# A change to a kernel

A Trainium2 kernel in raw Bass. Each change is traced through the code before it is run; then its result is given, and at the end why.

## The inputs

From the reference program:

~~~python
kernel_name = 'mk_gps_d1_gnn_r8_19b7ab'
~~~

The reference program's inputs, by name, type and shape:

~~~text
x: float32 [2500, 256]
src: int32 [42500]
dst: int32 [42500]
edge_attr_18: float32 [42500, 18]
edge_attr_256: float32 [42500, 256]
edge_attr_54: float32 [42500, 54]
L0_gnn_w_f1a: float32 [54, 64]
L0_gnn_w_f1b: float32 [64, 256]
L0_gnn_w_f2a: float32 [18, 64]
L0_gnn_w_f2b: float32 [64, 256]
L0_gnn_c1_wl: float32 [256, 256]
L0_gnn_c1_bl: float32 [256]
L0_gnn_c1_wr: float32 [256, 256]
L0_gnn_c2_wl: float32 [256, 256]
L0_gnn_c2_bl: float32 [256]
L0_gnn_c2_wr: float32 [256, 256]
L0_gnn_lin1_w: float32 [256, 256]
L0_gnn_lin1_b: float32 [256]
L0_gnn_lin2_w: float32 [256, 256]
L0_gnn_lin2_b: float32 [256]
L0_gnn_cat_w: float32 [512, 256]
L0_gnn_cat_b: float32 [256]
L0_gnn_gn_w: float32 [256]
L0_gnn_gn_b: float32 [256]
L0_gnn_gn_ms: float32 [256]
L0_mix_wq: float32 [256, 256]
L0_mix_bq: float32 [256]
L0_mix_wk: float32 [256, 256]
L0_mix_bk: float32 [256]
L0_mix_wv: float32 [256, 256]
L0_mix_bv: float32 [256]
L0_mix_wo: float32 [256, 256]
L0_mix_bo: float32 [256]
L0_ffn_W_gat: float32 [256, 16]
L0_ffn_att_src: float32 [4, 4]
L0_ffn_att_dst: float32 [4, 4]
L0_ffn_b_gat: float32 [16]
L0_ffn_ln_gamma: float32 [16]
L0_ffn_ln_beta: float32 [16]
L0_ffn_W1: float32 [4, 256, 512]
L0_ffn_b1: float32 [4, 512]
L0_ffn_W2: float32 [4, 512, 256]
L0_ffn_b2: float32 [4, 256]
L0_ffn_edge_index: int32 [2, 131072]
~~~

## The kernel

This version passes the check below. Parts that the changes do not touch are left out, as marked.

~~~python
from contextlib import ExitStack
import numpy as np
import concourse.bass as bass
from concourse import mybir
ALU = mybir.AluOpType
ACT = mybir.ActivationFunctionType
F32 = mybir.dt.float32
BF16 = mybir.dt.bfloat16
I32 = mybir.dt.int32
F22 = mybir.dt.float32r
AX = mybir.AxisListType.X
RMAX = bass.bass_isa.ReduceOp.max
P = 128
N = 2500
C = 256
NB = 125
T = N // NB
NW = 500
NC = N // NW
BW = NW // NB
E1 = 42500
CT = 7
CH = P * CT
NCH = 48
WIN = 64
NWIN = NCH
LAST = -(-(E1 - (NCH - 1) * CH) // CT)
DEPTH = 3
KV = 4
FT = 4
IDX = 6
AHEAD = 2
MIXER = 8 * NC
FOLDS = 5
BY_POOL = (1,)
BY_SCALAR = (0, 2, 3)
BY_VECTOR = (4,)
AFFINE = (3, 4)
KV_LAG = 3
E2 = 131072
EC = E2 // P
HEADS, NEXP = 4, 4
HE = HEADS * NEXP
TS = HE + HEADS
TD = 2 * HEADS
G = 8
ROUNDS = 12
LEAD = 3
STEPS = NC * (NEXP - 1)
DW = 500
DH = N // DW
QUADS = (6, 5, 6, 5)
SAFE = 16.0
SORT_BLOCKS = (0, 5, 5, 5, 0)
SORTED = sum(SORT_BLOCKS)
EVEN = 72
TAIL = 8 * SORTED - EVEN
KCAP = EC + 4 * G
LOWER = 32
UPPER = -(-N // LOWER)
RCOLS = 4 * sum(QUADS)
CCOLS = RCOLS * ROUNDS
HID = 512
HM = HID // P
HALF = NW // 2
MAGIC = 12582912.0
EPS = 1e-5
class Steps:
    def __init__(self, eng, sem):
        self.eng, self.sem, self.base, self.k = eng, sem, 0, 0
    def did(self, ins):
        ins.then_inc(self.sem, 1)
        self.k += 1
    def settle(self):
        self.eng.wait_ge(self.sem, self.base + self.k)
    def then(self, ins):
        self.did(ins)
        self.settle()
    def restart(self, base):
        self.base, self.k = base, 0
def build(nc, x, src, dst, ea54, ea256, edges, wf1aT, wf1b, wlrT, lin, catw, vecs,
          wkv, bkv, wq, wo, wgat, atts, attd, bgat, lng, lnb,
          w1, b1, w2, b2, out):
    with ExitStack() as ctx:
        def sb(name, shape, dt=F32):
            return ctx.enter_context(nc.sbuf_tensor(name, shape, dt))
        def sem(name):
            return ctx.enter_context(nc.semaphore(name))
        psum = ctx.enter_context(nc.psum_tensor("psum", [P, 8, 512], F32))
        bank = [psum[:, i, :] for i in range(8)]
        xn_rows_d = nc.dram_tensor("xn_rows", [N, C], F32).ap()
        source_rows_d = nc.dram_tensor("source_rows", [N, TS], F32).ap()
        dest_rows_d = nc.dram_tensor("dest_rows", [N, TD], F32).ap()
        tails_d = nc.dram_tensor("tails", [2 * P, TAIL], F32).ap()
        counts_d = nc.dram_tensor("counts", [UPPER, LOWER], F32).ap()
        segment_maxima_d = nc.dram_tensor("segment_maxima", [N, HEADS], F32).ap()
# ... lines 97 to 112 left out
        NCOL = 14
# ... lines 114 to 121 left out
        celli = sb("celli", [P, 8], I32)
# ... lines 123 to 133 left out
        kbuf = shared[:, 0:KCAP]
# ... lines 135 to 144 left out
        TU = 2 * DH * TS + DW
        values = [parts[:, TU * i:TU * i + 2 * DH * TS].rearrange("p (k d v) -> p k d v", k=2, d=DH) for i in range(2)]
        digit = [parts[:, TU * i + 2 * DH * TS:TU * i + TU] for i in range(2)]
        LOW = 20608
        low = sb("low", [P, LOW])
        HIGH = 13440
        high = sb("high", [P, HIGH])
        def cut(buf, off, *shape, dt=None):
            n = int(np.prod(shape))
            v = buf[:, off:off + n]
            if dt is not None:
                v = v.bitcast(dt)
                if dt == BF16:
                    shape = shape[:-1] + (shape[-1] * 2,)
            if len(shape) == 1:
                return v
            names = "abcd"[:len(shape)]
            return v.rearrange(f"p ({' '.join(names)}) -> p {' '.join(names)}",
                               **{c: s for c, s in zip(names[1:], shape[1:])})
        HTW = N + WIN
# ... lines 165 to 189 left out
        Y = cut(low, 0, T, NEXP, C)
# ... lines 191 to 206 left out
        HT = cut(high, o, 2, N)
        o += T * C
        L = cut(high, o, 4, NW); o += 4 * NW
        KEYS = HIGH - EC
# ... lines 211 to 216 left out
        tab = cut(high, o, T, 24); o += T * 24
        td = cut(high, o, T, TD); o += T * TD
        b2b = cut(high, o, NEXP * C); o += NEXP * C
        key_int = cut(high, o, G, dt=I32); o += G
        dest_int = cut(high, o, G, dt=I32); o += G
        index = [cut(high, o + 2 * G * i, 2, G, dt=I32) for i in range(2)]; o += 4 * G
        digits = [cut(high, o + 2 * G * i, 2, G) for i in range(2)]; o += 4 * G
        lower_digit = cut(high, o, G); o += G
        sources = [cut(high, o + G * TS * i, G, TS) for i in range(2)]; o += 2 * G * TS
        dests = [cut(high, o + G * TD * i, G, TD) for i in range(2)]; o += 2 * G * TD
# ... lines 227 to 234 left out
        wg = cut(high, o, 2, 24); o += 48
        attb = cut(high, o, 2 * HE); o += 2 * HE
        logit_ends = cut(high, o, 16); o += 16
        logit_ends_all = cut(high, o, 16); o += 16
        GATS = o
        assert GATS <= KEYS
        o = 4096
        ssrc = cut(high, o, EC, dt=I32); o += EC
        sdst = cut(high, o, EC, dt=I32); o += EC
        sidx = cut(high, o, 1, dt=I32); o += 1
        sdf = cut(high, o, 1); o += 1
        srow = cut(high, o, TS); o += TS
        srel = cut(high, o, HEADS); o += HEADS
        segment_max = cut(high, o, T, HEADS); o += T * HEADS
        o = 4096
        hid = cut(high, o, HM, NW); o += HM * NW
        upper_hot = [cut(high, o + i * 12 * UPPER, 6, UPPER, 2, dt=BF16) for i in range(2)]; o += 24 * UPPER
        lower_hot = [cut(high, o + i * 12 * LOWER, 6, LOWER, 2, dt=BF16) for i in range(2)]; o += 24 * LOWER
        assert o <= 4096 + T * C, o
        o = GATS
        zeros = cut(high, o, DW); o += DW
        assert o <= HIGH, o
        o = 0
        agg = cut(high, o, T, TS); o += T * TS
        f1 = cut(high, o, T, HE); o += T * HE
        f2 = cut(high, o, T, HE); o += T * HE
        vsum = cut(high, o, DW); o += DW
        node_counts = cut(high, o, T); o += T
        scores = cut(high, o, T, 4); o += T * 4
# ... lines 264 to 269 left out
        def col(i, mm):
            return cols[:, 2 * i + mm:2 * i + mm + 1]
# ... lines 272 to 277 left out
        vector_steps_second_half = sem("vector_steps_second_half")
        waits_passed = sem("waits_passed")
        scalar_steps = sem("scalar_steps")
        folds_multiplied = sem("folds_multiplied")
# ... lines 282 to 351 left out
        logits_reduced = sem("logits_reduced")
        tables_ready = sem("tables_ready")
        tails_sorted = sem("tails_sorted")
        tails_stored = sem("tails_stored")
        tails_loaded = sem("tails_loaded")
        rounds_counted = sem("rounds_counted")
        tables_stored = sem("tables_stored")
        span_compared = sem("span_compared")
        slow_edges_loaded = sem("slow_edges_loaded")
        slow_vector_steps = sem("slow_vector_steps")
        slow_sources_ready = sem("slow_sources_ready")
        slow_sources_gathered = sem("slow_sources_gathered")
        slow_maxima_by_partition = sem("slow_maxima_by_partition")
# ... lines 365 to 367 left out
        last_source_loaded = sem("last_source_loaded")
        round_indices_ready = sem("round_indices_ready")
        round_gathered = [sem(f"round_gathered{i}") for i in range(2)]
        logits_ready = sem("logits_ready")
        exponents_ready = sem("exponents_ready")
# ... lines 373 to 399 left out
        ROWS = (slice(0, 112), slice(112, NB))
        def normalised(eng, g):
            if g in BY_POOL:
                eng.wait_ge(rows_normalised_by_pool, BW * (BY_POOL.index(g) + 1))
            elif g in BY_SCALAR:
                eng.wait_ge(rows_normalised_by_scalar, BW * (BY_SCALAR.index(g) + 1))
            else:
                eng.wait_ge(rows_normalised, BW * (BY_VECTOR.index(g) + 1))
        def over(v, *shape):
            return v.unsqueeze(len(shape) - 1).broadcast_to(shape)
        @block.sync
        def _(sp):
# ... lines 412 to 463 left out
            for i in range(2):
                sp.dma_start(tails_d[P * i:P * i + P, :], kbuf[:, EVEN:EVEN + TAIL]).then_inc(tails_stored, 16)
            sp.wait_ge(tails_stored, 32)
            skewed = bass.AP(tails_d.tensor, 0, [[TAIL, P], [2 * TAIL + 1, TAIL]])
            sp.dma_start(tail, skewed, allow_slow_non_contiguous=True).then_inc(tails_loaded, 16)
            sp.wait_ge(cat_taken, 2 * NC + 2)
            sp.dma_start(wg[:, :, 0:HE], wgat.rearrange("(k p) n -> p k n", p=P)).then_inc(gat_vectors_loaded, 16)
            sp.dma_start(attb[:, 0:HE], atts.partition_broadcast(P)).then_inc(gat_vectors_loaded, 16)
            sp.dma_start(attb[:, HE:2 * HE], attd.partition_broadcast(P)).then_inc(gat_vectors_loaded, 16)
            for i, v in enumerate((bgat, lng, lnb)):
                sp.dma_start(bgb[:, HE * i:HE * i + HE], v.partition_broadcast(P)).then_inc(gat_vectors_loaded, 16)
            sp.dma_start(b2b, b2.rearrange("e c -> (e c)").partition_broadcast(P)).then_inc(gat_vectors_loaded, 16)
            sp.wait_ge(tables_ready, 1)
            for b in ROWS:
                sp.dma_start(source_rows_d.rearrange("(t p) c -> p t c", p=NB)[b], tab[b, :, 0:TS]).then_inc(tables_stored, 16)
            sp.wait_ge(span_compared, 1)
            wide = sp.value_load(celli[0:1, 3:4], min_val=0, max_val=1)
            with sp.If(wide):
                sp.dma_start(ssrc, edges[0].rearrange("(p c) -> p c", p=P)).then_inc(slow_edges_loaded, 16)
                sp.dma_start(sdst, edges[1].rearrange("(p c) -> p c", p=P)).then_inc(slow_edges_loaded, 16)
                sp.wait_ge(slow_maxima_reduced, 1)
                sp.dma_start(segment_maxima_d.rearrange("n h -> (n h)").unsqueeze(0), max_reduced[0:1, :]).then_inc(slow_maxima_stored, 16)
                sp.wait_ge(slow_maxima_stored, 16)
                sp.dma_start(segment_max[0:NB], segment_maxima_d.rearrange("(t p) h -> p t h", p=NB)).then_inc(slow_maxima_loaded, 16)
            sp.wait_ge(tables_ready, 2)
            for b in ROWS:
                sp.dma_start(dest_rows_d.rearrange("(t p) c -> p t c", p=NB)[b], td[b]).then_inc(tables_stored, 16)
            sp.wait_ge(tables_stored, 64)
            sp.dma_start(last[:, 0:TS], source_rows_d[N - 1, :].partition_broadcast(P)).then_inc(last_source_loaded, 16)
            for e in range(2, NEXP):
                sp.wait_ge(expert_multiplied, 1 + NC * (e - 1))
                sp.dma_start(W1s[e % 2], w1[e].rearrange("(k p) n -> p k n", p=P)).then_inc(expert_weights_loaded[e % 2], 16)
                sp.dma_start(W2s[e % 2], w2[e].rearrange("(k p) n -> p k n", p=P)).then_inc(expert_weights_loaded[e % 2], 16)
            sp.wait_ge(counts_taken, 1)
# ... lines 498 to 507 left out
        def _(pool):
# ... lines 509 to 525 left out
            with pool.Fori(0, npass) as p:
                def gather(i, j, rows):
                    pool.wait_ge(indices_loaded[j], (p * (NCH // IDX) + i) * 16 + 16)
                    for h, tiles in enumerate((range(0, 4), range(4, CT))):
                        pool.wait_ge(messages_summed, p * (2 * NCH) + i * (2 * IDX) + (2 * j + h + 1))
                        pool.sem_inc(waits_passed, 1)
                        for t in tiles:
                            pool.indirect_dma_start(
                                gath[j % DEPTH][0:rows, t, :], None, xn_rows_d,
                                bass.IndirectOffsetOnAxis(ap=srci[0:rows, j, t:t + 1], axis=0)
                            ).then_inc(sources_gathered[j % DEPTH][h], 16)
# ... lines 537 to 552 left out
                for mm in range(2):
                    v = HT[:, mm, NW * g:NW * g + NW]
                    pool.tensor_scalar(v, v, col(CA, mm), col(CBB, mm),
                                       ALU.mult, ALU.add).then_inc(graphnorm_applied_by_pool, 1)
            pool.wait_ge(logits_reduced, 1)
            pool.partition_all_reduce(logit_ends_all[:, 0:9], logit_ends[:, 0:9], P, RMAX).then_inc(reduced_over_partitions, 1)
            pool.wait_ge(span_compared, 1)
            wide = pool.value_load(celli[0:1, 3:4], min_val=0, max_val=1)
            with pool.If(wide):
                pool.wait_ge(tables_stored, 32)
                with pool.Fori(0, EC) as c:
                    pool.wait_ge(slow_sources_ready, c + 1)
                    pool.sem_inc(waits_passed, 1)
                    pool.indirect_dma_start(srow, None, source_rows_d,
                                            bass.IndirectOffsetOnAxis(ap=sidx, axis=0)).then_inc(slow_sources_gathered, 16)
                pool.wait_ge(slow_maxima_by_partition, 1)
                pool.partition_all_reduce(max_reduced, max_table_flat, P, RMAX).then_inc(slow_maxima_reduced, 1)
            pool.wait_ge(tables_stored, 64)
            pool.wait_ge(rounds_counted, 1)
            rem = pool.value_load(celli[0:1, 2:3], min_val=1, max_val=(EC - G * ROUNDS) // G + 1)
            def gathers(r, b):
                pool.wait_ge(round_indices_ready, r + 1)
                pool.sem_inc(waits_passed, 1)
                for t in range(G):
                    pool.indirect_dma_start(sources[b][:, t, :], None, source_rows_d,
                                            bass.IndirectOffsetOnAxis(ap=index[b][:, 0, t:t + 1], axis=0)).then_inc(round_gathered[b], 16)
                    pool.indirect_dma_start(dests[b][:, t, :], None, dest_rows_d,
                                            bass.IndirectOffsetOnAxis(ap=index[b][:, 1, t:t + 1], axis=0)).then_inc(round_gathered[b], 16)
            for r in range(ROUNDS):
                gathers(r, r % 2)
            with pool.Fori(0, rem) as r:
                gathers(r + ROUNDS, ROUNDS % 2)
            with pool.Fori(0, NC - 1) as n:
                for h in range(2):
                    pool.wait_ge(last_expert_taken, n * 2 + (h + 1))
                    v = Y[0:NB, bass.ds(n * BW + 2 * h, 2), NEXP - 1, :]
                    pool.tensor_tensor(v, v, b2b[0:NB, C * (NEXP - 1):].unsqueeze(1).broadcast_to((NB, 2, C)),
                                       ALU.add).then_inc(last_expert_biased, 1)
        @block.tensor
        def _(pe):
            pe.wait_ge(constants_made, 1)
            def turn_rows(rows, g, used, banks):
                for k in range(2):
                    u = used + 2 * g + k
                    if 2 * g + k >= len(banks):
                        pe.wait_ge(transposes_copied, u - len(banks) + 1)
                    for b in range(BW):
                        ins = pe.transpose(banks[(2 * g + k) % len(banks)][:, NB * b:NB * b + NB],
                                           rows[0:NB, BW * g + b, P * k:P * k + P], ident[0:NB, 0:NB])
                    ins.then_inc(rows_transposed, 1)
            def turn_group(g):
                normalised(pe, g)
                turn_rows(rows_n, g, 0, bank[0:4])
            turn_group(0)
            pe.wait_ge(weights_loaded[0], 16 * 2)
            def kv_sum(t):
                pe.wait_ge(k_feature_ready, t + 1)
                for c in range(2):
                    ins = pe.matmul(bank[6 + c][:, 0:C], rows_n[0:NB, t, P * c:P * c + P], kexp[0:NB, t % KV, :],
                                    start=(t == 0), stop=(t == T - 1))
                ins.then_inc(kv_summed, 1)
# ... lines 614 to 642 left out
            def fold(p, w):
                if w:
                    pe.wait_ge(folds_copied, p * 4 + w)
                else:
                    pe.wait_ge(key_sums_taken, 2)
                    pe.wait_ge(mix_taken, p * (2 * NC) + 2)
                for mm in range(2):
                    for k in range(2):
                        ins = pe.matmul(bank[7][:, C * mm:C * mm + C], wlr[w][k][:, P * mm:P * mm + P],
                                        linw[:, w // 2, k, :], start=(k == 0), stop=(k == 1))
                ins.then_inc(folds_multiplied, 1)
            def fold_biases(p):
                pe.wait_ge(folds_copied, p * 4 + 4)
                for b in range(2):
                    for mm in range(2):
                        for k in range(2):
                            ins = pe.matmul(bank[7][:, 2 * b + mm:1 + 2 * b + mm], linw[:, b, k, P * mm:P * mm + P],
                                            col(CBL1 + b, k), start=(k == 0), stop=(k == 1))
                ins.then_inc(biases_multiplied, 1)
# ... lines 662 to 690 left out
            def job(p, c):
                if c < FOLDS - 1:
                    fold(p, c)
                elif c == FOLDS - 1:
                    fold_biases(p)
                elif c < FOLDS + MIXER:
                    mixer(p, c - FOLDS)
# ... lines 698 to 701 left out
            def filters(q, use, j, h):
                if h == 0:
                    pe.wait_ge(features_loaded[j % 2], use * 32 + 32)
                pe.wait_ge(messages_ready, q * 2 + (h + 1))
                for t, r, slot in (((0, 0, 0), (2, 64, 0), (1, 0, 1), (3, 64, 1)),
                                   ((4, 0, 3), (5, 64, 2), (6, 64, 3)))[h]:
                    s = t + h
                    ins = pe.matmul(bank[2 + s // 2][:, C * (s % 2):C * (s % 2) + C],
                                    feat[j % 2][r:r + 54, slot, :], wf[r:r + 54, :], start=True, stop=True)
                ins.then_inc(filters_multiplied, 1)
            def sums(q, j, h):
                if h == 0:
                    pe.wait_ge(window_copied, q + 1)
                    pe.wait_ge(windows_selected, q + 1)
                pe.wait_ge(messages_ready, q * 2 + (h + 3))
                for t in (range(0, 4), range(4, CT))[h]:
                    g = slice(WIN * (t % 2), WIN * (t % 2) + WIN)
                    ins = pe.matmul(bank[j % 2][g, :], sel[j % 2][:, t, :], msgs[j % DEPTH][:, t, :],
                                    start=(t < 2), stop=(t >= CT - 2), skip_group_check=True)
                ins.then_inc(messages_summed, 1)
            def turn_window(v, w):
                pe.wait_ge(window_copied, v + 3)
                pe.wait_ge(window_added, v + 2)
                for f in range(4):
                    ins = pe.matmul(bank[6][:, WIN * f:WIN * f + WIN], wsum[w % 2][:, P * f:P * f + P], both[:, :],
                                    start=True, stop=True)
                ins.then_inc(window_transposed, 1)
# ... lines 729 to 740 left out
            with pe.Fori(0, NC) as n:
# ... lines 742 to 746 left out
                pe.wait_ge(window_added, npass * NWIN + 2)
                pe.sem_inc(waits_passed, 1)
                for u in range(4):
                    for k in range(2):
# ... lines 751 to 761 left out
            def turn_back(g):
                if g in AFFINE:
                    pe.wait_ge(graphnorm_applied_by_pool, 2 * (AFFINE.index(g) + 1))
                else:
                    pe.wait_ge(graphnorm_applied, g + 1)
                for t in range(BW * g, BW * g + BW):
                    if t >= 4:
                        pe.wait_ge(sum_rows_ready, t - 3)
                    for k in range(2):
                        ins = pe.transpose(bank[t % 4][0:NB, P * k:P * k + P], HT[:, k, NB * t:NB * t + NB],
                                           ident[:, :])
                    ins.then_inc(sum_transposed, 1)
            def table(g):
                pe.wait_ge(transposes_copied, 2 * NC + 2 * g + 2)
                for t in range(BW * g, BW * g + BW):
                    for k in range(2):
                        ins = pe.matmul(bank[4][0:NB, 24 * t:24 * t + 24], xT[:, k, NB * t:NB * t + NB], wg[:, k, :],
                                        start=(k == 0), stop=(k == 1))
                return ins
# ... lines 781 to 795 left out
            def tile_sums(r, i):
                pe.wait_ge(outer_ready, r * G + (i + 1))
                for k in range(2):
                    ins = pe.matmul(bank[6][0:DH * TS, 0:DW], values[i % 2][:, k].rearrange("p d v -> p (d v)"),
                                    digit[i % 2], start=False, stop=True, skip_group_check=True)
                ins.then_inc(outer_summed, 1)
            def quarter(r, k):
                pe.wait_ge(counts_ready, r * 4 + (k + 1))
                for t in range(QUADS[k]):
                    ins = pe.matmul(bank[7][:, 0:4 * UPPER], lower_hot[k % 2][:, t].rearrange("p a s -> p (a s)"),
                                    upper_hot[k % 2][:, t].rearrange("p a s -> p (a s)"),
                                    start=False, stop=True, skip_group_check=True)
                ins.then_inc(counts_summed, 1)
                tile_sums(r, 2 * k)
                tile_sums(r, 2 * k + 1)
            def hidden(e, n, r, part):
                for mm in part:
                    pe.wait_ge(hidden_ready, r * HM + (mm + 1))
                    for k in range(2):
                        ins = pe.matmul(bank[mm][:, 0:NW], W1s[e % 2][:, k, P * mm:P * mm + P],
                                        xT[:, k, bass.ds(n * NW, NW)], start=(k == 0), stop=(k == 1))
                    ins.then_inc(hidden_multiplied, 1)
            def results(e, r, part):
                for k in part:
                    pe.wait_ge(hidden_ready, r * HM + (k + 5))
                    for b in range(BW):
                        ins = pe.matmul(bank[4 + b // 2][0:NB, C * (b % 2):C * (b % 2) + C], hid[:, k, NB * b:NB * b + NB],
                                        W2s[e % 2][:, k, :], start=(k == 0 and b % 2 == 0), stop=(k == HM - 1),
                                        skip_group_check=True)
                    if k == HM - 1:
                        ins.then_inc(expert_multiplied, 1)
# ... lines 827 to 839 left out
                    quarter(r - LEAD, 2)
                results(e, r, (2, 3))
                if with_round:
                    quarter(r - LEAD, 3)
            pe.wait_ge(expert_weights_loaded[0], 32)
            pe.wait_ge(sum_rows_ready, T)
            hidden(0, 0, 0, range(HM))
            table(NC - 2)
            table(NC - 1).then_inc(tables_multiplied, 1)
            pe.wait_ge(sums_cleared, 1)
            pe.matmul(bank[6][0:DH * TS, 0:DW], zeros[:, 0:DH * TS], zeros, start=True, stop=True,
                      skip_group_check=True)
            pe.matmul(bank[7][:, 0:4 * UPPER], zeros[:, 0:P], zeros[:, 0:4 * UPPER], start=True, stop=True,
                      skip_group_check=True)
            pe.wait_ge(tables_ready, 1)
            pe.wait_ge(expert_taken, 1)
            results(0, 0, range(HM))
            for e in range(NEXP - 1):
                if e:
# ... lines 859 to 869 left out
            ins.then_inc(counts_added, 1)
            pe.wait_ge(rounds_counted, 1)
            rem = pe.value_load(celli[0:1, 2:3], min_val=1, max_val=(EC - G * ROUNDS) // G + 1)
            with pe.Fori(0, rem) as i:
# ... lines 874 to 893 left out
            for h in range(2):
                for k in range(HM):
                    pe.wait_ge(hidden_ready, (NC - 1 + STEPS) * HM + (k + 5))
                    for b in range(2):
                        ins = pe.matmul(bank[4 + h][0:NB, C * b:C * b + C], hid[:, k, NB * (2 * h + b):NB * (2 * h + b) + NB],
# ... lines 899 to 902 left out
        def _(act):
# ... lines 904 to 921 left out
            def deviation(k, g):
                b = slice(BW * g, BW * g + BW)
                act.wait_ge(stats_ready, NC * k + g + 1)
                act.activation(sd[0:NB, b], mv[0:NB, b, 1], ACT.Sqrt, bias=epsc[0:NB, :]).then_inc(deviation_ready, 1)
            def turned(g, used, banks):
                for k in range(2):
                    act.wait_ge(rows_transposed, used + 2 * g + k + 1)
                    act.copy(xT[:, k, NW * g:NW * g + NW],
                             banks[(2 * g + k) % len(banks)][:, 0:NW]).then_inc(transposes_copied, 1)
            def normalise_group(k, g, out_rows):
                act.wait_ge(scale_ready, NC * k + g + 1)
                for t in range(BW * g, BW * g + BW):
                    act.activation(out_rows[0:NB, t, :], x_rows[0:NB, t, :], ACT.Identity, bias=sd[0:NB, t:t + 1],
                                   scale=rs[0:NB, t:t + 1]).then_inc(rows_normalised_by_scalar, 1)
            def key_exponent(t):
                act.wait_ge(kv_taken, t + 1)
                act.activation(kexp[0:NB, t % KV, :], kraw[0:NB, t % KV, :], ACT.Exp)
                act.activation(kraw[0:NB, t % KV, :], kraw[0:NB, t % KV, :], ACT.Relu).then_inc(k_exponent, 1)
# ... lines 940 to 953 left out
            def copy_fold(p, w):
                act.wait_ge(folds_multiplied, p * 4 + (w + 1))
                act.copy(folded[:, w, :, :].rearrange("p a b -> p (a b)"), bank[7]).then_inc(folds_copied, 1)
# ... lines 957 to 985 left out
            def square(p, c, h):
                ts = (slice(0, 4), slice(4, CT))[h]
                act.wait_ge(first_messages_ready, (p * NCH + c) * 2 + (h + 1))
                act.activation(gate[c % DEPTH][:, ts, :], gate[c % DEPTH][:, ts, :], ACT.Square).then_inc(gates_squared, 1)
            def copy_window(p, w, b):
                act.wait_ge(messages_summed, p * (2 * NCH) + 2 * (w + 1 + DEPTH))
                act.wait_ge(window_transposed, p * NWIN + (w + 1))
                act.copy(wsum[b], bank[b]).then_inc(window_copied, 1)
# ... lines 994 to 1036 left out
            def exponents(r):
                act.wait_ge(logits_ready, r + 1)
                act.activation(weighted[:, :, HE:TS], edge_logit, ACT.Exp).then_inc(exponents_ready, 1)
            def gelus(e, r):
                act.wait_ge(expert_multiplied, r + 1)
                for mm in range(HM):
                    act.wait_ge(hidden_multiplied, r * HM + (mm + 1))
                    act.activation(hid[:, mm, :], bank[mm][:, 0:NW],
                                   ACT.Gelu, bias=b1c[:, e * HM + mm:e * HM + mm + 1]).then_inc(hidden_ready, 1)
            for s in range(STEPS):
                gelus(s // NC, s)
# ... lines 1048 to 1053 left out
            def last_gelus(n):
                gelus(NEXP - 1, STEPS + n)
            def last_results(n):
                act.wait_ge(expert_multiplied, STEPS + n + 2)
                for h in range(2):
                    act.copy(Y[0:NB, n * BW + 2 * h:n * BW + 2 * h + 2, NEXP - 1, :],
                             bank[4 + h][0:NB, :].rearrange("p (b c) -> p b c", b=2)).then_inc(last_expert_taken, 1)
            act.wait_ge(rounds_counted, 1)
            rem = act.value_load(celli[0:1, 2:3], min_val=1, max_val=(EC - G * ROUNDS) // G + 1)
            with act.If(rem - 1):
                with act.Fori(1, rem) as r:
                    exponents(r + ROUNDS)
            act.wait_ge(outer_summed, rem * G + (G * ROUNDS + 2))
            act.copy(vsum[0:DH * TS, :], bank[6][0:DH * TS, 0:DW]).then_inc(value_sums_copied, 1)
            last_gelus(0)
            act.wait_ge(last_arguments, 2)
# ... lines 1070 to 1082 left out
        def _(dve):
# ... lines 1084 to 1095 left out
            def measure(rows, g):
                for t in range(BW * g, BW * g + BW):
                    st.did(dve.bn_stats(stats[0:NB, t, :], rows[0:NB, t, :]))
                st.settle()
                for t in range(BW * g, BW * g + BW):
                    ins = dve.bn_aggr(mv[0:NB, t, :], stats[0:NB, t, :])
                ins.then_inc(stats_ready, 1)
            def scale(k, g):
                b = slice(BW * g, BW * g + BW)
                dve.wait_ge(deviation_ready, NC * k + g + 1)
                if (g < NC - 1) if k else (g in BY_SCALAR):
                    st.then(dve.reciprocal(rs[0:NB, b], sd[0:NB, b]))
                    STT(sd[0:NB, b], mv[0:NB, b, 0], -1.0, rs[0:NB, b], ALU.mult, ALU.mult).then_inc(scale_ready, 1)
                else:
                    dve.reciprocal(rs[0:NB, b], sd[0:NB, b]).then_inc(scale_ready, 1)
            def normalise(rows, out_rows, k, g):
                scale(k, g)
                dve.wait_ge(scale_ready, NC * k + g + 1)
                for t in range(BW * g, BW * g + BW):
                    TS1(out_rows[0:NB, t, :], rows[0:NB, t, :], mv[0:NB, t, 0:1], rs[0:NB, t:t + 1],
                        ALU.subtract, ALU.mult).then_inc(rows_normalised, 1)
            def take_keys(t):
                dve.wait_ge(weights_loaded[0], 16 * 2)
                dve.wait_ge(kv_multiplied, t + 1)
                if t >= KV:
                    dve.wait_ge(kv_summed, t - KV + 1)
                TT(kraw[0:NB, t % KV, :], bank[4 + t % 2][0:NB, 0:C], bkv_s[0:NB, 0:C], ALU.add).then_inc(kv_taken, 1)
# ... lines 1123 to 1131 left out
            def window_ends(part):
                if part == 0:
                    dve.wait_ge(destinations_loaded, 16)
                    st.then(dve.tensor_copy(nrel[:, :, :], nrel[:, :, :].bitcast(I32)))
                    st.did(dve.tensor_reduce(small[:, 0:NWIN], nrel_w, AX, ALU.min))
                else:
                    dve.tensor_reduce(small[:, NWIN:2 * NWIN], nrel_w, AX, ALU.max)
                    st.settle()
                    dve.tensor_scalar(small[:, 0:NWIN], small[:, 0:NWIN], -1.0, None, ALU.mult).then_inc(windows_measured, 1)
# ... lines 1141 to 1156 left out
            def key_map(t):
                dve.wait_ge(k_exponent, t + 1)
                STT(kexp[0:NB, t % KV, :], kexp[0:NB, t % KV, :], 1.0, kraw[0:NB, t % KV, :],
                    ALU.min, ALU.add).then_inc(k_feature_ready, 1)
                dve.wait_ge(k_feature_ready, t + 1)
                if t:
                    dve.wait_ge(keys_summed, t)
                    TT(key_sum[0:NB, :], key_sum[0:NB, :], kexp[0:NB, t % KV, :], ALU.add).then_inc(keys_summed, 1)
                else:
                    dve.tensor_copy(key_sum[0:NB, :], kexp[0:NB, 0, :]).then_inc(keys_summed, 1)
# ... lines 1167 to 1177 left out
            def select(p, c):
                dve.wait_ge(messages_summed, p * (2 * NCH) + (2 * c + 4))
                STT(sel[c % 2], nrel[:, c, :].unsqueeze(2).broadcast_to((P, CT, WIN)), -1.0,
                    iota[:, 0:WIN].unsqueeze(1).broadcast_to((P, CT, WIN)), ALU.mult, ALU.is_equal).then_inc(windows_selected, 1)
# ... lines 1182 to 1194 left out
            def take_biases(p):
                dve.wait_ge(biases_multiplied, p + 1)
                TT(fbias[:, :], bank[7][:, 0:4], cols[:, 2 * CLB1:2 * CLB1 + 4], ALU.add).then_inc(biases_folded, 1)
            def mixer(p, i):
                n, k = divmod(i, 8)
                m = p * NC + n
                if k < 2:
                    dve.wait_ge(q_exponent, m * 2 + (k + 1))
                    STT(q_feature[k], q_feature[k], 1.0, bank[7][:, 0:NW], ALU.min, ALU.add).then_inc(q_feature_ready, 1)
                elif k in (2, 4):
                    c = k // 2 - 1
# ... lines 1206 to 1212 left out
            def second_half(i):
                c = i % 8 // 2 - 1
                dve.reciprocal(att[:, c, HALF:NW], att[:, c, HALF:NW]).then_inc(normaliser_inverted, 1)
# ... lines 1216 to 1222 left out
                def filtered(h):
                    dve.wait_ge(sources_gathered[d][h], use * (16 * (4, CT - 4)[h]))
                    dve.wait_ge(filters_multiplied, q * 2 + (h + 5))
                    TT(banks[h], banks[h], gath[d][:, halves[h], :], ALU.mult).then_inc(sources_filtered, 1)
                def first(h):
                    dve.wait_ge(sources_filtered, q * 2 + (h + 1))
                    TT(gath[d][:, halves[h], :], banks[h], gate[d][:, halves[h], :], ALU.mult).then_inc(first_messages_ready, 1)
                def second(h):
                    dve.wait_ge(gates_squared, q * 2 + (h + 1))
                    TT(gate[d][:, halves[h], :], banks[h], gate[d][:, halves[h], :], ALU.mult).then_inc(messages_ready, 1)
# ... lines 1233 to 1245 left out
            def add_window(p, c, w):
                v = p * NWIN + c
                if c == 0:
                    dve.wait_ge(rows_cleared, NC)
                dve.wait_ge(window_transposed, v + 3)
                dve.wait_ge(window_added, v + 2)
                dve.sem_inc(waits_passed, 1)
                at = dve.value_load(basei[0:1, bass.ds(c, 1)], min_val=0, max_val=N)
                TT(hT[:, :, bass.ds(at, WIN)], hT[:, :, bass.ds(at, WIN)],
                   bank[6][:, 0:4 * WIN].rearrange("p (f w) -> p f w", f=4), ALU.add).then_inc(window_added, 1)
# ... lines 1256 to 1274 left out
            def sort_step(st, s):
                st.did(dve.max(srt[:, :], ekey))
                st.settle()
                dve.sem_inc(waits_passed, 1)
                st.did(dve.match_replace(ekey, srt[:, :], ekey, 0.0))
                st.then(dve.tensor_copy(kbuf[:, bass.ds(s * 8, 8)], srt[:, :]))
                dve.sem_inc(waits_passed, 1)
            def leaky(n):
                for u in range(4):
                    dve.wait_ge(dense_biased, n * 4 + (u + 5))
                    STT(L[:, u, :], L[:, u, :], 0.1, L[:, u, :], ALU.mult, ALU.max).then_inc(dense_leaky, 1)
            def measure_features(n):
                for mm in range(2):
                    dve.wait_ge(cat_taken, n * 2 + (mm + 3))
                    st.did(dve.bn_stats(gstat[:, mm, bass.ds(n, 1), :].rearrange("p o s -> p (o s)"),
                                        HT[:, mm, bass.ds(n * NW, NW)]))
# ... lines 1291 to 1296 left out
            A, B = cnt_a[:, 0:EC], cnt_b[:, 0:EC]
# ... lines 1298 to 1320 left out
            st.then(dve.tensor_copy(celli[:, 1:2], cellf[:, 1:2]))
            dve.sem_inc(waits_passed, 1)
            srem = dve.value_load(celli[0:1, 1:2], min_val=1, max_val=EC // 8 - SORTED)
            measure_features(0)
# ... lines 1325 to 1337 left out
            sort_steps, st = st, Steps(dve, vector_steps_second_half)
            dve.sem_inc(waits_passed, 1)
            for mm in range(2):
                st.did(dve.bn_aggr(gmv[:, mm, :], gstat[:, mm, :, :]))
# ... lines 1342 to 1384 left out
            sort_steps.settle()
            dve.sem_inc(waits_passed, 1)
            dve.memset(zeros, 0.0).then_inc(sums_cleared, 1)
            dve.wait_ge(tails_loaded, 16)
# ... lines 1389 to 1391 left out
            for s in range(TAIL // 8):
                dve.sem_inc(waits_passed, 1)
                st.then(dve.max(srt[:, :], tail))
                dve.sem_inc(waits_passed, 1)
                st.did(dve.match_replace(tail, srt[:, :], tail, 0.0))
                st.then(dve.tensor_copy(kbuf[:, EVEN + 8 * s:EVEN + 8 * s + 8], srt[:, :]))
            dve.wait_ge(tables_multiplied, 1)
            dve.tensor_copy(tab[0:NB], bank[4][0:NB, 0:24 * T].rearrange("p (t c) -> p t c", t=T)).then_inc(tables_ready, 1)
            dve.wait_ge(tables_ready, 1)
            st.then(dve.memset(logit_ends, -3e38))
            st.did(dve.tensor_copy(logit_ends[:, 8:9], small[:, 1:2]))
            st.did(dve.tensor_reduce(logit_ends[0:NB, 0:4], tab[0:NB, :, HE:TS].rearrange("p t h -> p h t"), AX, ALU.max))
            st.then(dve.tensor_reduce(logit_ends[0:NB, 4:8], tab[0:NB, :, HE:TS].rearrange("p t h -> p h t"), AX, ALU.min))
            TS1(logit_ends[0:NB, 4:8], logit_ends[0:NB, 4:8], -1.0, None, ALU.mult).then_inc(logits_reduced, 1)
            st.did(dve.tensor_copy(td[0:NB, :, 0:4], tab[0:NB, :, TS:24]))
            dve.wait_ge(reduced_over_partitions, 3)
            st.then(TT(td[0:NB, :, 4:8], tab[0:NB, :, TS:24],
                       logit_ends_all[0:NB, 0:4].unsqueeze(1).broadcast_to((NB, T, 4)), ALU.add))
            st.then(TT(logit_ends[:, 12:16], logit_ends_all[:, 0:4], logit_ends_all[:, 4:8], ALU.add))
            st.then(dve.tensor_reduce(cellf[:, 3:4], logit_ends[:, 12:16], AX, ALU.max))
            st.then(TS1(cellf[:, 3:4], cellf[:, 3:4], SAFE, None, ALU.is_gt))
            dve.tensor_copy(celli[:, 3:4], cellf[:, 3:4]).then_inc(span_compared, 1)
            dve.wait_ge(span_compared, 1)
            dve.sem_inc(waits_passed, 1)
            wide = dve.value_load(celli[0:1, 3:4], min_val=0, max_val=1)
            with dve.If(wide):
# ... lines 1418 to 1441 left out
                slow_steps.then(TT(segment_max[0:NB], segment_max[0:NB], logit_ends_all[0:NB, 4:8].unsqueeze(1).broadcast_to((NB, T, 4)), ALU.subtract))
                slow_steps.then(TT(segment_max[0:NB], segment_max[0:NB], tab[0:NB, :, HE:TS], ALU.max))
                slow_steps.then(TT(td[0:NB, :, 4:8], tab[0:NB, :, TS:24], segment_max[0:NB], ALU.add))
            STT(td[0:NB, :, 4:8], td[0:NB, :, 4:8], 0.2, td[0:NB, :, 4:8], ALU.mult, ALU.max).then_inc(tables_ready, 1)
            dve.wait_ge(tables_ready, 2)
            st.then(TS1(cellf[:, 5:6], logit_ends_all[:, 8:9], 1.0 / G, (EVEN - G * ROUNDS + 3.5) / G, ALU.mult, ALU.add))
            st.then(TS1(cellf[:, 5:6], cellf[:, 5:6], MAGIC, None, ALU.add))
            st.then(TS1(cellf[:, 5:6], cellf[:, 5:6], -MAGIC, 1.0, ALU.add, ALU.max))
            st.then(TT(cellf[:, 5:6], cellf[:, 5:6], cellf[:, 4:5], ALU.max))
            dve.tensor_copy(celli[:, 2:3], cellf[:, 5:6]).then_inc(rounds_counted, 1)
            dve.wait_ge(rounds_counted, 1)
            dve.sem_inc(waits_passed, 1)
            rem = dve.value_load(celli[0:1, 2:3], min_val=1, max_val=(EC - G * ROUNDS) // G + 1)
            def prepare(r, b):
                index_b, digits_b = index[b], digits[b]
                st.then(TS1(key_int, kbuf[:, bass.ds(r * G, G)], -1.0, None, ALU.add))
                st.did(TS1(index_b[:, 0], key_int, 4095, None, ALU.bitwise_and))
                st.then(TS1(dest_int, key_int, 12, None, ALU.arith_shift_right))
                st.did(TS1(index_b[:, 0], index_b[:, 0], float(N - 1), None, ALU.min))
                st.did(TS1(digits_b[:, 0], dest_int, 0.5, 1.0 / DW, ALU.add, ALU.mult))
                st.then(TS1(index_b[:, 1], dest_int, 0.0, None, ALU.max))
                st.then(TS1(digits_b[:, 0], digits_b[:, 0], -0.5, MAGIC, ALU.add, ALU.add))
                st.then(TS1(digits_b[:, 0], digits_b[:, 0], -MAGIC, None, ALU.add))
                STT(digits_b[:, 1], digits_b[:, 0], -float(DW), dest_int, ALU.mult, ALU.add).then_inc(round_indices_ready, 1)
            def logits(r, b, use):
                dve.wait_ge(round_gathered[b], use * (32 * G))
                st.then(TT(edge_logit, sources[b][:, :, HE:TS], dests[b][:, :, 0:4], ALU.add))
                st.then(STT(edge_logit, edge_logit, 0.2, edge_logit, ALU.mult, ALU.max))
                TT(edge_logit, edge_logit, dests[b][:, :, 4:8], ALU.subtract).then_inc(logits_ready, 1)
            def weigh(r, b, following, first=False):
                dve.wait_ge(round_indices_ready, r + 1)
                if not first:
                    dve.wait_ge(outer_ready, r * G)
                st.did(TT(upper_digit_hot, over(digits[b][:, 0], P, G, DH), iota[:, 0:DH].unsqueeze(1).broadcast_to((P, G, DH)), ALU.is_equal))
                st.did(dve.tensor_copy(lower_digit, digits[b][:, 1]))
                dve.wait_ge(exponents_ready, r + 1)
                st.then(TT(weighted[:, :, 0:HE].rearrange("p t (h e) -> p t h e", h=HEADS),
# ... lines 1479 to 1484 left out
            def tile(r, i):
                dve.wait_ge(outer_summed, r * G + (i + 1))
                TS1(digit[i % 2], iota[:, :], lower_digit[:, i:i + 1], None, ALU.is_equal)
                TT(values[i % 2], upper_digit_hot[:, i:i + 1, :].unsqueeze(3).broadcast_to((P, 2, DH, TS)),
                   weighted_parts[:, i, :, :].unsqueeze(2).broadcast_to((P, 2, DH, TS)), ALU.mult).then_inc(outer_ready, 1)
            def quarter(r, k):
                dve.wait_ge(counts_summed, r * 4 + (k + 1))
                q = QUADS[k]
                for buf, of, d in ((upper_hot[k % 2], cnt_upper, UPPER), (lower_hot[k % 2], cnt_lower, LOWER)):
                    quads = of[:, bass.ds(r * RCOLS + 4 * sum(QUADS[:k]), 4 * q)].rearrange("p (q s) -> p q s", s=4)
                    ins = TT(buf[:, 0:q], quads.unsqueeze(2).broadcast_to((P, q, d, 4)),
                             digit_quads[:, 0:d, :].unsqueeze(1).broadcast_to((P, q, d, 4)), ALU.is_equal)
                ins.then_inc(counts_ready, 1)
                tile(r, 2 * k)
                tile(r, 2 * k + 1)
            prepare(0, 0)
            prepare(1, 1)
            R = slice(0, NB)
            per_round = 15
            def take(e, n):
                r = n + e * NC
                dve.wait_ge(expert_multiplied, r + 2)
                TT(Y[0:NB, bass.ds(n * BW, BW), e, :], psum[0:NB, 4:6, :].rearrange("p b (t c) -> p (b t) c", c=C),
                   b2b[0:NB, C * e:C * e + C].unsqueeze(1).broadcast_to((NB, BW, C)), ALU.add).then_inc(expert_taken, 1)
            take(0, 0)
            take(0, 1)
            dve.wait_ge(last_source_loaded, 16)
            st.did(TT(own_exp[R], tab[R, :, HE:TS], tab[R, :, TS:24], ALU.add))
            st.then(TT(last_exp[R], tab[R, :, TS:24], last[R, HE:TS].unsqueeze(1).broadcast_to((NB, T, 4)), ALU.add))
            st.did(STT(own_exp[R], own_exp[R], 0.2, own_exp[R], ALU.mult, ALU.max))
            st.then(STT(last_exp[R], last_exp[R], 0.2, last_exp[R], ALU.mult, ALU.max))
            st.did(TT(own_exp[R], own_exp[R], td[R, :, 4:8], ALU.subtract))
            TT(last_exp[R], last_exp[R], td[R, :, 4:8], ALU.subtract).then_inc(last_arguments, 1)
            for s in range(2, LEAD):
                take(0, s)
# ... lines 1520 to 1522 left out
            for r in range(ROUNDS):
# ... lines 1524 to 1528 left out
                take((r + LEAD) // NC, (r + LEAD) % NC)
            dve.wait_ge(counts_summed, 4 * ROUNDS + 2)
            dve.tensor_copy(pair_counts, bank[7][:, 0:4 * UPPER]).then_inc(counts_copied, 1)
            for t in range(2):
# ... lines 1533 to 1564 left out
            def by_value(i):
                return bgb[R, HE * i:HE * i + HE].unsqueeze(1).broadcast_to((NB, T, HE))
# ... lines 1567 to 1621 left out
def kernel(**a):
# ... lines 1623 to 1625 left out
    EP = NCH * CH
    def pad(v, fill):
        return np.concatenate([v, np.full((EP - E1,) + v.shape[1:], fill, v.dtype)])
# ... lines 1629 to 1654 left out
    aps = {k[3:]: nc.dram_tensor(k, v.shape, mybir.dt.from_np(v.dtype), kind="ExternalInput").ap()
           for k, v in arrays.items()}
    out = nc.dram_tensor("out_rows", (N, C), F32, kind="ExternalOutput").ap()
# ... lines 1658 to 1661 left out
~~~

## The check

Each version is built for the chip and then run in the instruction-level simulator with its race detector on. The run must end, and the outputs must be finite and agree with the reference within bounds. A version can fail by a data race, a semaphore race, a deadlock, NaN or inf, wrong values, a read of memory that it has not written, or a refusal by the build. The simulator fills memory that was never written with NaN and refuses most reads of bytes that still belong to an earlier tile.

## Change 1, to the kernel above

~~~diff
--- before.py
+++ after.py
@@ -238,7 +238,7 @@
         logit_ends_all = cut(high, o, 16); o += 16
         GATS = o
         assert GATS <= KEYS
-        o = 4096
+        o = 4096 + HM * NW
         ssrc = cut(high, o, EC, dt=I32); o += EC
         sdst = cut(high, o, EC, dt=I32); o += EC
         sidx = cut(high, o, 1, dt=I32); o += 1
@@ -246,6 +246,7 @@
         srow = cut(high, o, TS); o += TS
         srel = cut(high, o, HEADS); o += HEADS
         segment_max = cut(high, o, T, HEADS); o += T * HEADS
+        assert o <= 4096 + T * C
         o = 4096
         hid = cut(high, o, HM, NW); o += HM * NW
         upper_hot = [cut(high, o + i * 12 * UPPER, 6, UPPER, 2, dt=BF16) for i in range(2)]; o += 24 * UPPER
@@ -355,7 +356,8 @@
         tails_stored = sem("tails_stored")
         tails_loaded = sem("tails_loaded")
         rounds_counted = sem("rounds_counted")
-        tables_stored = sem("tables_stored")
+        source_rows_stored = sem("source_rows_stored")
+        dest_rows_stored = sem("dest_rows_stored")
         span_compared = sem("span_compared")
         slow_edges_loaded = sem("slow_edges_loaded")
         slow_vector_steps = sem("slow_vector_steps")
@@ -475,7 +477,7 @@
             sp.dma_start(b2b, b2.rearrange("e c -> (e c)").partition_broadcast(P)).then_inc(gat_vectors_loaded, 16)
             sp.wait_ge(tables_ready, 1)
             for b in ROWS:
-                sp.dma_start(source_rows_d.rearrange("(t p) c -> p t c", p=NB)[b], tab[b, :, 0:TS]).then_inc(tables_stored, 16)
+                sp.dma_start(source_rows_d.rearrange("(t p) c -> p t c", p=NB)[b], tab[b, :, 0:TS]).then_inc(source_rows_stored, 16)
             sp.wait_ge(span_compared, 1)
             wide = sp.value_load(celli[0:1, 3:4], min_val=0, max_val=1)
             with sp.If(wide):
@@ -487,8 +489,8 @@
                 sp.dma_start(segment_max[0:NB], segment_maxima_d.rearrange("(t p) h -> p t h", p=NB)).then_inc(slow_maxima_loaded, 16)
             sp.wait_ge(tables_ready, 2)
             for b in ROWS:
-                sp.dma_start(dest_rows_d.rearrange("(t p) c -> p t c", p=NB)[b], td[b]).then_inc(tables_stored, 16)
-            sp.wait_ge(tables_stored, 64)
+                sp.dma_start(dest_rows_d.rearrange("(t p) c -> p t c", p=NB)[b], td[b]).then_inc(dest_rows_stored, 16)
+            sp.wait_ge(source_rows_stored, 32)
             sp.dma_start(last[:, 0:TS], source_rows_d[N - 1, :].partition_broadcast(P)).then_inc(last_source_loaded, 16)
             for e in range(2, NEXP):
                 sp.wait_ge(expert_multiplied, 1 + NC * (e - 1))
@@ -556,10 +558,16 @@
                                        ALU.mult, ALU.add).then_inc(graphnorm_applied_by_pool, 1)
             pool.wait_ge(logits_reduced, 1)
             pool.partition_all_reduce(logit_ends_all[:, 0:9], logit_ends[:, 0:9], P, RMAX).then_inc(reduced_over_partitions, 1)
+            pool.wait_ge(source_rows_stored, 32)
+            pool.wait_ge(round_indices_ready, 1)
+            pool.sem_inc(waits_passed, 1)
+            for t in range(G):
+                pool.indirect_dma_start(sources[0][:, t, :], None, source_rows_d,
+                                        bass.IndirectOffsetOnAxis(ap=index[0][:, 0, t:t + 1], axis=0)).then_inc(round_gathered[0], 16)
             pool.wait_ge(span_compared, 1)
             wide = pool.value_load(celli[0:1, 3:4], min_val=0, max_val=1)
             with pool.If(wide):
-                pool.wait_ge(tables_stored, 32)
+                pool.wait_ge(source_rows_stored, 32)
                 with pool.Fori(0, EC) as c:
                     pool.wait_ge(slow_sources_ready, c + 1)
                     pool.sem_inc(waits_passed, 1)
@@ -567,9 +575,10 @@
                                             bass.IndirectOffsetOnAxis(ap=sidx, axis=0)).then_inc(slow_sources_gathered, 16)
                 pool.wait_ge(slow_maxima_by_partition, 1)
                 pool.partition_all_reduce(max_reduced, max_table_flat, P, RMAX).then_inc(slow_maxima_reduced, 1)
-            pool.wait_ge(tables_stored, 64)
-            pool.wait_ge(rounds_counted, 1)
-            rem = pool.value_load(celli[0:1, 2:3], min_val=1, max_val=(EC - G * ROUNDS) // G + 1)
+            pool.wait_ge(dest_rows_stored, 32)
+            for t in range(G):
+                pool.indirect_dma_start(dests[0][:, t, :], None, dest_rows_d,
+                                        bass.IndirectOffsetOnAxis(ap=index[0][:, 1, t:t + 1], axis=0)).then_inc(round_gathered[0], 16)
             def gathers(r, b):
                 pool.wait_ge(round_indices_ready, r + 1)
                 pool.sem_inc(waits_passed, 1)
@@ -578,8 +587,10 @@
                                             bass.IndirectOffsetOnAxis(ap=index[b][:, 0, t:t + 1], axis=0)).then_inc(round_gathered[b], 16)
                     pool.indirect_dma_start(dests[b][:, t, :], None, dest_rows_d,
                                             bass.IndirectOffsetOnAxis(ap=index[b][:, 1, t:t + 1], axis=0)).then_inc(round_gathered[b], 16)
-            for r in range(ROUNDS):
+            for r in range(1, ROUNDS):
                 gathers(r, r % 2)
+            pool.wait_ge(rounds_counted, 1)
+            rem = pool.value_load(celli[0:1, 2:3], min_val=1, max_val=(EC - G * ROUNDS) // G + 1)
             with pool.Fori(0, rem) as r:
                 gathers(r + ROUNDS, ROUNDS % 2)
             with pool.Fori(0, NC - 1) as n:
@@ -843,9 +854,10 @@
                     quarter(r - LEAD, 3)
             pe.wait_ge(expert_weights_loaded[0], 32)
             pe.wait_ge(sum_rows_ready, T)
-            hidden(0, 0, 0, range(HM))
+            hidden(0, 0, 0, (0, 1))
             table(NC - 2)
             table(NC - 1).then_inc(tables_multiplied, 1)
+            hidden(0, 0, 0, (2, 3))
             pe.wait_ge(sums_cleared, 1)
             pe.matmul(bank[6][0:DH * TS, 0:DW], zeros[:, 0:DH * TS], zeros, start=True, stop=True,
                       skip_group_check=True)
@@ -1395,6 +1407,19 @@
                 dve.sem_inc(waits_passed, 1)
                 st.did(dve.match_replace(tail, srt[:, :], tail, 0.0))
                 st.then(dve.tensor_copy(kbuf[:, EVEN + 8 * s:EVEN + 8 * s + 8], srt[:, :]))
+            def prepare(r, b):
+                index_b, digits_b = index[b], digits[b]
+                st.then(TS1(key_int, kbuf[:, bass.ds(r * G, G)], -1.0, None, ALU.add))
+                st.did(TS1(index_b[:, 0], key_int, 4095, None, ALU.bitwise_and))
+                st.then(TS1(dest_int, key_int, 12, None, ALU.arith_shift_right))
+                st.did(TS1(index_b[:, 0], index_b[:, 0], float(N - 1), None, ALU.min))
+                st.did(TS1(digits_b[:, 0], dest_int, 0.5, 1.0 / DW, ALU.add, ALU.mult))
+                st.then(TS1(index_b[:, 1], dest_int, 0.0, None, ALU.max))
+                st.then(TS1(digits_b[:, 0], digits_b[:, 0], -0.5, MAGIC, ALU.add, ALU.add))
+                st.then(TS1(digits_b[:, 0], digits_b[:, 0], -MAGIC, None, ALU.add))
+                STT(digits_b[:, 1], digits_b[:, 0], -float(DW), dest_int, ALU.mult, ALU.add).then_inc(round_indices_ready, 1)
+            prepare(0, 0)
+            prepare(1, 1)
             dve.wait_ge(tables_multiplied, 1)
             dve.tensor_copy(tab[0:NB], bank[4][0:NB, 0:24 * T].rearrange("p (t c) -> p t c", t=T)).then_inc(tables_ready, 1)
             dve.wait_ge(tables_ready, 1)
@@ -1452,17 +1477,6 @@
             dve.wait_ge(rounds_counted, 1)
             dve.sem_inc(waits_passed, 1)
             rem = dve.value_load(celli[0:1, 2:3], min_val=1, max_val=(EC - G * ROUNDS) // G + 1)
-            def prepare(r, b):
-                index_b, digits_b = index[b], digits[b]
-                st.then(TS1(key_int, kbuf[:, bass.ds(r * G, G)], -1.0, None, ALU.add))
-                st.did(TS1(index_b[:, 0], key_int, 4095, None, ALU.bitwise_and))
-                st.then(TS1(dest_int, key_int, 12, None, ALU.arith_shift_right))
-                st.did(TS1(index_b[:, 0], index_b[:, 0], float(N - 1), None, ALU.min))
-                st.did(TS1(digits_b[:, 0], dest_int, 0.5, 1.0 / DW, ALU.add, ALU.mult))
-                st.then(TS1(index_b[:, 1], dest_int, 0.0, None, ALU.max))
-                st.then(TS1(digits_b[:, 0], digits_b[:, 0], -0.5, MAGIC, ALU.add, ALU.add))
-                st.then(TS1(digits_b[:, 0], digits_b[:, 0], -MAGIC, None, ALU.add))
-                STT(digits_b[:, 1], digits_b[:, 0], -float(DW), dest_int, ALU.mult, ALU.add).then_inc(round_indices_ready, 1)
             def logits(r, b, use):
                 dve.wait_ge(round_gathered[b], use * (32 * G))
                 st.then(TT(edge_logit, sources[b][:, :, HE:TS], dests[b][:, :, 0:4], ALU.add))
@@ -1497,8 +1511,6 @@
                 ins.then_inc(counts_ready, 1)
                 tile(r, 2 * k)
                 tile(r, 2 * k + 1)
-            prepare(0, 0)
-            prepare(1, 1)
             R = slice(0, NB)
             per_round = 15
             def take(e, n):
~~~

### Trace

**Step 1. The hunks in order.**
- Slow-path buffers `ssrc`…`segment_max` in `high` move from 4096 to `4096 + HM * NW`, and an assert is added.
- `tables_stored` splits into `source_rows_stored` and `dest_rows_stored`.
- Sync: source stores increment the first and dest stores the second. The load of `last` waits for source rows at 32.
- Pool: eight source gathers for round 0 are issued before `span_compared`. The slow path waits `source_rows_stored`.
- Pool: eight dest gathers follow `dest_rows_stored` at 32. The static loop starts at 1. The `rounds_counted` wait and `rem` load move behind it.
- Tensor: `hidden(0, 0, 0, ...)` splits into banks 0, 1 before the tables (bank 4) and banks 2, 3 after.
- Vector: `prepare` and its calls for rounds 0 and 1 move to just after the tail sort.

**Step 2. Space in `high`.** HM*NW = 4*500 = 2000, so the slow block starts at 6096. Its size is 1024 + 1024 + 1 + 1 + 20 + 4 + 80 = 2154, ending at 8250. The assert limit is 4096 + 20*256 = 9216, so it holds. `hid` covers 4096 to 6096 and no longer touches the slow block. `upper_hot` and `lower_hot` begin at 6096 and take 24*79 + 24*32 = 2664, ending at 8760, so they alias the slow block. Could they be written while the slow block is live? They are written in the vector `quarter`, which stands after the vector `If(wide)` in program order. The last load into `segment_max` is consumed by the vector `slow_steps.then(TT(segment_max...` lines, each settled. That closes the alias.

**Step 3. Older contents of 6096 to 8250.** `HT` has 5000 columns; its printed size step of T*C matches the 4096 to 9216 range used by the asserts. `turn_back` reads it, and its results reach `sum_rows_ready` T, awaited by the tensor engine before it issues `hidden`. `tables_multiplied` comes later, then `tables_ready` 1, then Sync's slow loads. The readers are finished.

**Step 4. Source store counts.** `ROWS` has two slices, so each new semaphore reaches exactly 32. Pool waits 32 for sources before reading `source_rows_d`, and 32 for dests before reading `dest_rows_d`. Nothing else increments either, so full counts cannot be met by a mixture. That is the Trainium skill's DMA rule that only the full increment means the data has landed.

**Step 5. Load of `last`.** It reads only `source_rows_d` and waits for 32. It still follows `sp.wait_ge(tables_ready, 2)` in Sync's program. Did any later writer rely on the old 64 to protect `td` while it was being stored? `own_exp` and `last_exp` read `td` and are computed from it; `logits(0)` waits for 256 on `round_gathered[0]`, which includes dest gathers behind `dest_rows_stored` 32. No printed line overwrites `td` between. The addresses of `own_exp` and `last_exp` are left out.

**Step 6. Could the early Pool block hang?** Pool waits `logits_reduced`, reduces, then waits source rows and index 1. Source rows need Sync at `tables_ready` 1, which the vector engine increments before `logits_reduced`. `round_indices_ready` is 1 and then 2 even before `tables_ready`. The reduction that the vector engine needs (`reduced_over_partitions` 3) stands ahead of the new waits. No cycle forms. In the wide branch the slow gathers merely queue behind eight others.

**Step 7. Early `prepare`: inputs.** It reads `kbuf[:, 0:8]` and `[8:16]`. EVEN is 72, so these columns come from `sort_step`, whose steps are closed by `sort_steps.settle()`. The tail loop writes from column 72 and ends each trip with `st.then`. The inputs are final.

**Step 8. Early `prepare`: outputs.** `key_int`, `dest_int`, `index`, `digits` and `sources[0]` follow `tab`, `td`, `b2b` in one running layout. Might `L` still be read there? `measure_features(n)` waits `cat_taken` at n*2+mm+3; its last value for n=4, mm=1 is 12 = 2*NC+2, the same threshold Sync uses before filling this region. That group statistic is taken before the tail sort. The buffers written between old and new places (`tab`, `td`, `logit_ends`, the slow block) have separate offsets. The slow temporaries in left-out lines cannot be checked.

**Step 9. Step counting.** Each `prepare` makes eight `st` steps, and `st` is already the second-half counter. The slow branch uses `slow_steps`, so a skipped branch leaves `st` consistent. The total before the rounds is unchanged. Within `prepare`, `dest_int` is consumed only after a `then`. The final STT is covered by the `round_indices_ready` wait in `weigh` and on Pool.

**Step 10. Gather counts.** Round 0: 8*16 + 8*16 = 256 = `32 * G`, what `logits` awaits for use 1. Round 1 uses buffer 1. Round 2 needs `round_indices_ready` 3, still prepared inside the rounds. Round 11 uses buffer 1. The dynamic loop starts at round 12 on `ROUNDS % 2` = 0, as before. A partial 128 cannot satisfy 256, and no later buffer-0 increment is issued before index 3. Source gathers write `sources[0]` and dest gathers `dests[0]`, disjoint.

**Step 11. Missing `sem_inc`.** Between `wait_ge(dest_rows_stored, 32)` and the first dest gather there is no `sem_inc(waits_passed, 1)`, although printed gathers have one. Is that a fault? The wait is itself in Pool's stream ahead of the DMA, and the Trainium skill says a DMA's semaphore wait happens on the issuing sequencer before dispatch. The index bytes were awaited earlier. The order stands; a builder rule here is not shown.

**Step 12. Late `rem`.** Pool reads `celli[0:1, 2:3]` after `rounds_counted` 1 and before its only use, the dynamic loop. Rounds 1 to 11 do not need it.

**Step 13. Tensor reordering.** `hidden(…, (0, 1))` increments `hidden_multiplied` to 2 and the second part to 4, the order `gelus` reads. `sum_rows_ready` T, awaited once, frees banks 0 to 3. Scalar may read bank 0 or 1 while the tensor engine writes 2, 3 or 4, different banks. `table` finishes in bank 4 before `tables_multiplied`; the vector engine copies bank 4 while banks 2, 3 and then 6, 7 are written. `results` still waits `tables_ready` 1. `hidden_ready` 3 and 4 were already needed before the tables in the old order, so the later wait adds no cycle.

**Step 14. Weighing.** Every examined suspicion closes. The riskiest new access is the early gather into `sources[0]`, reading `source_rows_d` through `index[0]`; `pool.wait_ge(source_rows_stored, 32)` and `pool.wait_ge(round_indices_ready, 1)` close it. Remaining doubt lies in unseen aliases of the left-out slow temporaries and in the uncovered wait of step 11. The forecast is a pass.

Verdict before the run: it passes the check (chance of passing: 86 in 100).

### Result

The version passed the check. It also gave the right result on a Trainium2 chip.

## Why change 1 passed

A near version failed with a semaphore race:

~~~text
SemaphoreRace: SP (I-352) increments semaphore 206:tables_stored from 32 to 48 and is not ordered after Pool (I-844)'s wait for it >= 32, which can be met by SP (I-329) (incremented it to 16), SP (I-330) (incremented it to 32) and also by SP (I-330) (incremented it to 32) and this update: on hardware the wait may pass after either.
~~~

From that version to this one (the hunks that bear on the fault; 2 others are left out):

~~~diff
--- before.py
+++ after.py
@@ -356,5 +357,6 @@
         tails_loaded = sem("tails_loaded")
         rounds_counted = sem("rounds_counted")
-        tables_stored = sem("tables_stored")
+        source_rows_stored = sem("source_rows_stored")
+        dest_rows_stored = sem("dest_rows_stored")
         span_compared = sem("span_compared")
         slow_edges_loaded = sem("slow_edges_loaded")
@@ -476,5 +478,5 @@
             sp.wait_ge(tables_ready, 1)
             for b in ROWS:
-                sp.dma_start(source_rows_d.rearrange("(t p) c -> p t c", p=NB)[b], tab[b, :, 0:TS]).then_inc(tables_stored, 16)
+                sp.dma_start(source_rows_d.rearrange("(t p) c -> p t c", p=NB)[b], tab[b, :, 0:TS]).then_inc(source_rows_stored, 16)
             sp.wait_ge(span_compared, 1)
             wide = sp.value_load(celli[0:1, 3:4], min_val=0, max_val=1)
@@ -488,6 +490,6 @@
             sp.wait_ge(tables_ready, 2)
             for b in ROWS:
-                sp.dma_start(dest_rows_d.rearrange("(t p) c -> p t c", p=NB)[b], td[b]).then_inc(tables_stored, 16)
-            sp.wait_ge(tables_stored, 64)
+                sp.dma_start(dest_rows_d.rearrange("(t p) c -> p t c", p=NB)[b], td[b]).then_inc(dest_rows_stored, 16)
+            sp.wait_ge(source_rows_stored, 32)
             sp.dma_start(last[:, 0:TS], source_rows_d[N - 1, :].partition_broadcast(P)).then_inc(last_source_loaded, 16)
             for e in range(2, NEXP):
@@ -557,5 +559,5 @@
             pool.wait_ge(logits_reduced, 1)
             pool.partition_all_reduce(logit_ends_all[:, 0:9], logit_ends[:, 0:9], P, RMAX).then_inc(reduced_over_partitions, 1)
-            pool.wait_ge(tables_stored, 32)
+            pool.wait_ge(source_rows_stored, 32)
             pool.wait_ge(round_indices_ready, 1)
             pool.sem_inc(waits_passed, 1)
@@ -566,5 +568,5 @@
             wide = pool.value_load(celli[0:1, 3:4], min_val=0, max_val=1)
             with pool.If(wide):
-                pool.wait_ge(tables_stored, 32)
+                pool.wait_ge(source_rows_stored, 32)
                 with pool.Fori(0, EC) as c:
                     pool.wait_ge(slow_sources_ready, c + 1)
@@ -574,5 +576,5 @@
                 pool.wait_ge(slow_maxima_by_partition, 1)
                 pool.partition_all_reduce(max_reduced, max_table_flat, P, RMAX).then_inc(slow_maxima_reduced, 1)
-            pool.wait_ge(tables_stored, 64)
+            pool.wait_ge(dest_rows_stored, 32)
             for t in range(G):
                 pool.indirect_dma_start(dests[0][:, t, :], None, dest_rows_d,
~~~

The place most easily broken is Pool's early round-0 gather from `source_rows_d`, now issued before `span_compared`. It is kept right by `pool.wait_ge(source_rows_stored, 32)`: the two source stores bring that semaphore to exactly 32, and nothing else increments it.

The near version waited there on `tables_stored`, which the dest stores also raised, to 64. The message says that SP (I-352) takes it from 32 to 48 and is not ordered after Pool (I-844)'s wait for 32. I-844 is the early wait by elimination: the only other wait for 32 stands under `pool.If(wide)`, where `slow_maxima_reduced` orders the dest stores after it. Sync's dest stores wait for `tables_ready` 2. The vector engine's path to that needs Pool's `reduced_over_partitions`, which precedes the early wait, so with the wide branch skipped nothing makes Sync wait for Pool to pass it, or for the source stores to land.

The rule comes from the message: an increment that could also meet a wait must be ordered after that wait, or after the increments that the wait counts. The DMA page warns likewise that two DMAs in flight on one semaphore can fill each other's counts.

In the kernel before the change, the wait for 32 stood only under `pool.If(wide)`. There Sync held its dest stores behind `sp.wait_ge(slow_maxima_reduced, 1)`, raised by Pool after that wait. The other waits asked for the final 64.

Dest gathers have `pool.wait_ge(dest_rows_stored, 32)`, again a final total.

The trace in hindsight. The forecast was right. Step 4 decided it: each new semaphore ends at exactly 32, so its counts "cannot be met by a mixture". It did not say that the old shared semaphore would have raced at the early wait, but its reason is the one that matters. Recounts agree: eight `st` steps per `prepare`, 128 + 128 = 256 gather increments, and a slow block ending at 8250. Step 10 relied on left-out round lines for the third `prepare`; steps 5 and 8 left unseen addresses open. The simulator pass settles step 11's doubt for the checker: no `sem_inc` is needed after the dest wait. The chip's right result is reported separately. Whether the inputs took the wide branch is not printed, but the near version's race could be reported only with that branch skipped.

To carry over. When a wait for a partial count of a shared DMA semaphore is moved earlier, check that every later increment is still ordered after that wait or after the increments that it counts, or that each group of stores has its own semaphore whose final total is the awaited value.
